# A change to a kernel

A Trainium2 kernel in Tile for eight cores. Each change is traced through the code before it is run; then its result is given, and at the end why.

## The inputs

From the reference program:

~~~python
kernel_name = 'mk_flamingo_gated_d1_seqx_r4_7cbdac'
~~~

The reference program's inputs, by name, type and shape, before any split over the cores:

~~~text
x: bfloat16 [4, 512, 256]
ctx_512: bfloat16 [4, 512, 128]
g_xattn: bfloat16 [1]
g_ffn: bfloat16 [1]
L0_xattn_Wk: bfloat16 [256, 256]
L0_xattn_bk: bfloat16 [256]
L0_xattn_Wq: bfloat16 [256, 256]
L0_xattn_bq: bfloat16 [256]
L0_xattn_Wv: bfloat16 [256, 256]
L0_xattn_bv: bfloat16 [256]
L0_xattn_Wck: bfloat16 [128, 256]
L0_xattn_bck: bfloat16 [256]
L0_xattn_Wcq: bfloat16 [256, 256]
L0_xattn_bcq: bfloat16 [256]
L0_xattn_Wcv: bfloat16 [128, 256]
L0_xattn_bcv: bfloat16 [256]
L0_xattn_Wp: bfloat16 [256, 256]
L0_xattn_bp: bfloat16 [256]
L0_ffn_router_w: bfloat16 [8, 256]
L0_ffn_w1: bfloat16 [8, 256, 512]
L0_ffn_w2: bfloat16 [8, 512, 256]
~~~

## The kernel

This version passes the check below.

~~~python
import numpy as np
import concourse.bass as bass
import concourse.tile as tile
from concourse import mybir
from concourse.kernels.custom_comms.mesh import tile_mesh_allgather_device
F32 = mybir.dt.float32
BF16 = mybir.dt.bfloat16
U32 = mybir.dt.uint32
ACTF = mybir.ActivationFunctionType
ALU = mybir.AluOpType
GROUPS = [list(range(8))]
def input_shard_spec():
    b = ("core_a", "core_b")
    return {"x": (b, None, None), "ctx_512": (b, None, None)}
def _consts():
    m = np.zeros((2, 128, 64), np.float32)
    for p in range(2):
        k = np.arange(128)[:, None]
        i = np.arange(64)[None, :]
        m[p] = (k <= 2 * i + p).astype(np.float32)
    m = np.concatenate([m, m], axis=2)
    ev = np.zeros((128, 2), np.float32)
    r = np.arange(128)
    ev[:, 0] = ((r // 16) % 2 == 0)
    ev[:, 1] = ((r // 16) % 2 == 1)
    io = np.tile(np.arange(8, dtype=np.float32)[None], (128, 1))
    misc = np.concatenate([ev, io, np.eye(128, dtype=np.float32)], axis=1)
    return m, misc
def kernel(tc, ins, outs):
    nc = tc.nc
    out = outs[0]
    pid = nc.partition_id()
    par = pid % 2
    mask_np, misc_np = _consts()
    mask_d = nc.inline_tensor(mask_np)
    misc_d = nc.inline_tensor(misc_np)
    x, ctx = ins["x"], ins["ctx_512"]
    W = {k[len("L0_xattn_"):]: v for k, v in ins.items() if k.startswith("L0_xattn_")}
    rw, w1, w2 = ins["L0_ffn_router_w"], ins["L0_ffn_w1"], ins["L0_ffn_w2"]
    from contextlib import ExitStack
    with ExitStack() as es:
        cst = es.enter_context(tc.tile_pool(name="cst", bufs=1))
        wk = es.enter_context(tc.tile_pool(name="wk", bufs=2))
        psA = es.enter_context(tc.tile_pool(name="psA", bufs=1, space=bass.MemoryType.PSUM))
        def T(shape, dt, name):
            return cst.tile(shape, dt, name=name)
        def WT(shape, dt, tag, bufs=2):
            return wk.tile(shape, dt, tag=tag, name=tag, bufs=bufs)
        pools = {}
        def PS():
            return pools["S"].tile([128, 2, 512], F32, tag="s", name="s")
        acc = psA.tile([128, 512], F32, name="acc")
        msc = psA.tile([128, 512], F32, name="msc")
        def PM(dt=F32):
            return msc if dt == F32 else msc.bitcast(dt)
        xs = T([128, 4, 256], BF16, "xs")
        xv = x[0].rearrange("(t p) c -> p t c", p=128)
        misc = T([128, 138], F32, "misc")
        cs = T([128, 4, 128], BF16, "cs")
        nc.sync.dma_start(xs[:, 0:2, :], xv[:, 0:2, :])
        nc.scalar.dma_start(misc[:], misc_d[:, :])
        nc.sync.dma_start(cs[:], ctx[0].rearrange("(t p) c -> p t c", p=128))
        eyef = misc[:, 10:138]
        wt, bt = {}, {}
        def loadw(n, eng):
            kk = W[n].shape[0] // 128
            t = T([128, kk, 256], BF16, "w_" + n)
            eng.dma_start(t[:], W[n].rearrange("(k p) o -> p k o", p=128))
            wt[n] = t
        def loadb(n, eng):
            t = T([128, 2], BF16, "b_" + n)
            eng.dma_start(t[:], W[n].rearrange("(c p) -> p c", p=128))
            bt[n] = t
        neghalf = T([128, 4], F32, "neghalf")
        gx = T([128, 2], BF16, "gx")
        nc.gpsimd.memset(neghalf[:], -0.5)
        for n in ("bcq", "bck", "bq", "bk"):
            loadb(n, nc.gpsimd)
        for i, n in enumerate(("g_xattn", "g_ffn")):
            nc.gpsimd.dma_start(gx[:, i:i + 1], ins[n][None, :].broadcast_to([128, 1]))
        loadw("Wck", nc.scalar)
        nc.sync.dma_start(xs[:, 2:4, :], xv[:, 2:4, :])
        loadw("Wcq", nc.sync)
        loadw("Wcv", nc.sync)
        loadw("Wk", nc.sync)
        loadw("Wq", nc.sync)
        loadw("Wv", nc.sync)
        loadw("Wp", nc.sync)
        xq = T([128, 2, 256], BF16, "xq")
        xqv = x[0].rearrange("(t i two) c -> i t two c", t=2, two=2)
        eyeb = T([128, 128], BF16, "eyeb")
        nc.vector.tensor_copy(eyeb[:], eyef)
        st = T([128, 4, 6], F32, "st")
        mv = T([128, 4, 2], F32, "mv")
        rs = T([128, 4], F32, "rs")
        rst = T([128, 4], F32, "rst")
        xn = T([128, 4, 256], BF16, "xn")
        xnT = T([128, 2, 512], BF16, "xnT")
        def ln1_stats(t):
            nc.vector.bn_stats(st[:, t, :], xs[:, t, :])
            nc.vector.bn_aggr(mv[:, t, :], st[:, t, :])
        def ln1_rstd(h):
            sl = slice(2 * h, 2 * h + 2)
            nc.vector.tensor_scalar(rs[:, sl], mv[:, sl, 1], 1e-5, None, ALU.add)
            nc.gpsimd.tensor_tensor(rst[:, sl], rs[:, sl], neghalf[:, sl], ALU.pow)
        def ln1_apply(t):
            nc.vector.tensor_scalar(xn[:, t, :], xs[:, t, :], mv[:, t, 0:1], rst[:, t:t + 1],
                                    ALU.subtract, ALU.mult)
        def ln1_T(h, pt):
            pt = pt.bitcast(BF16)[:, 0:512].rearrange("p (k f) -> p k f", k=2)
            for k in range(2):
                for t in range(2):
                    nc.tensor.transpose(pt[:, k, t * 128:(t + 1) * 128],
                                        xn[:, 2 * h + t, k * 128:(k + 1) * 128], eyeb[:])
            nc.vector.tensor_copy(xnT[:, :, h * 256:(h + 1) * 256], pt)
        xnq = xnT.rearrange("c k (i two) -> c k i two", two=2)
        kcT = T([128, 2, 512], BF16, "kcT")
        kT = T([128, 2, 512], BF16, "kT")
        qcm = T([128, 2, 2, 256], BF16, "qcm")
        qm = T([128, 2, 2, 256], BF16, "qm")
        va = {n: T([128, 4, 16, 17], BF16, "va_" + n) for n in ("v", "cv")}
        bf = {n: T([128, 2], F32, "bf_" + n) for n in ("bcq", "bck", "bq", "bk")}
        ev2 = T([128, 2, 256], BF16, "ev2")
        cT = T([128, 512], BF16, "cT")
        def mm_k(n, src, kk, c, k0, kn, pk):
            for k in range(kk):
                rhs = src[:, k, k0:k0 + kn] if kk == 2 else src[:, k0:k0 + kn]
                nc.tensor.matmul(pk, lhsT=wt[n][:, k, c * 128:(c + 1) * 128], rhs=rhs,
                                 start=(k == 0), stop=(k == kk - 1))
        def mm_q(n, c, q0, qn, pq):
            for k in range(2):
                nc.tensor.matmul(pq, lhsT=wt[n][:, k, c * 128:(c + 1) * 128],
                                 rhs=xnq[:, k, q0:q0 + qn, bass.ds(par, 1)],
                                 start=(k == 0), stop=(k == 1))
        def ev_q(bias, dst, c, q0, qn, pq):
            nc.vector.scalar_tensor_tensor(dst[:, c, :, q0:q0 + qn], pq[:, None, :].broadcast_to([128, 2, qn]),
                                           bias[:, c:c + 1], ev2[:, :, 0:qn], ALU.add, ALU.mult)
        def mm_v(n, src, kk, t0, pv):
            for d in range(2):
                for k in range(kk):
                    sl = slice((t0 + d) * 128, (t0 + d + 1) * 128)
                    nc.tensor.matmul(pv[:, d * 256:(d + 1) * 256], lhsT=src[:, k, sl] if kk == 2 else src[:, sl],
                                     rhs=wt[n][:, k, :], start=(k == 0), stop=(k == kk - 1))
        def vsplit(pv):
            return pv.rearrange("p (t h d) -> p t h d", t=2, d=16)
        ps0 = [T([128, 4, 256], BF16, f"p0_{i}") for i in range(4)]
        ps1 = [T([128, 2, 512], BF16, f"p1_{i}") for i in range(4)]
        pcs = [T([128, 2, 512], BF16, f"pc_{i}") for i in range(4)]
        mask = T([128, 1, 128], BF16, "mask")
        class Unit:
            pass
        def heads2(u):
            c, i = divmod(u, 4)
            ha = 8 * c + (0, 4, 1, 5)[i]
            return ha, ha + 2
        def mk(kind, t, u):
            U = Unit()
            U.kind, U.t, U.u = kind, t, u
            if kind == "c":
                U.heads = heads2(u)
                U.ksrc, U.qsrc, U.v = kcT, qcm, "cv"
                U.blocks = [(j, j * 128, t * 128, 128, j * 128) for j in range(4)]
                U.P = pcs[u % 4]
            elif t == 0:
                U.heads = tuple(4 * u + d for d in range(4))
                U.ksrc, U.qsrc, U.v = kT, qm, "v"
                U.blocks = [(1, 0, 64, 64, 0), (0, 64, 0, 128, 128)]
                U.P = ps0[u % 4]
            else:
                U.heads = heads2(u)
                U.ksrc, U.qsrc, U.v = kT, qm, "v"
                U.blocks = [(3, 0, 192, 64, 0), (2, 64, 128, 128, 128), (0, 192, 128, 128, 256),
                            (1, 320, 128, 128, 384)]
                U.P = ps1[u % 4]
            return U
        def S_ops(U):
            if not hasattr(U, "s"):
                U.s = PS()
            nh = len(U.heads)
            res = []
            for b in range(2):
                ops = []
                hs = U.heads[b:b + 1] if nh == 2 else U.heads[2 * b:2 * b + 2]
                for d, h in enumerate(hs):
                    c, hh = divmod(h, 8)
                    s, eo = divmod(hh, 2)
                    for (j, o, q0, qn, _) in U.blocks:
                        base = o + d * 256
                        ops.append((U.s[:, b, base:base + qn],
                                    U.ksrc[32 * s:32 * s + 32, c, j * 128:(j + 1) * 128],
                                    U.qsrc[32 * s:32 * s + 32, c, eo, q0:q0 + qn]))
                res.append(ops)
            return res
        def S_emit(us):
            lists = []
            for U in us:
                lists += S_ops(U)
            n = max(len(l) for l in lists)
            for i in range(n):
                for l in lists:
                    if i < len(l):
                        nc.tensor.matmul(l[i][0], lhsT=l[i][1], rhs=l[i][2], start=True, stop=True)
        def E_emit(U, last=False):
            if U.kind == "c":
                nc.scalar.activation(U.P[:], U.s[:], ACTF.Exp, scale=0.25)
                return
            if U.t == 0:
                nc.scalar.activation(U.P[:, :, 64:256],
                                     U.s.rearrange("p b (d f) -> p (b d) f", f=256)[:, :, 0:192],
                                     ACTF.Exp, scale=0.25)
                n = 4
            else:
                nc.scalar.activation(U.P[:, :, 64:512], U.s[:, :, 0:448], ACTF.Exp, scale=0.25)
                n = 2
            eng = nc.vector if U.t == 0 or last else nc.gpsimd
            eng.tensor_tensor(U.P[:, :, 64:192], U.P[:, :, 64:192],
                                             mask[:].broadcast_to([128, n, 128]), ALU.mult)
        def PV_emit(U):
            for d, h in enumerate(U.heads):
                n = len(U.blocks)
                for i, (j, _, _, _, po) in enumerate(U.blocks):
                    o = U.a0 + (h % 8) * 17
                    nc.tensor.matmul(acc[:, o:o + 17], lhsT=U.P[:, d, po:po + 128],
                                     rhs=va[U.v][:, j, h, :], start=(i == 0), stop=(i == n - 1))
        def norm(a0, hf, dst):
            av = acc[:, a0:a0 + 136].rearrange("p (h d) -> p h d", d=17)
            r = WT([128, 8, 1], F32, "rden")
            nc.vector.reciprocal(r[:], av[:, :, 16:17])
            nc.vector.tensor_tensor(dst[:, hf * 128:hf * 128 + 128].rearrange("p (h d) -> p h d", d=16),
                                    av[:, :, 0:16], r[:].broadcast_to([128, 8, 16]), ALU.mult)
        st2 = T([128, 2, 6], F32, "st2")
        mv2 = T([128, 2, 2], F32, "mv2")
        x1 = T([128, 2, 256], F32, "x1")
        gates = T([128, 2, 8], F32, "gates")
        x2T = T([128, 2, 2, 128], BF16, "x2T")
        ycT = T([128, 2, 2, 128], BF16, "ycT")
        hpre = T([128, 8, 512], BF16, "hpre")
        tg = T([128, 2], F32, "tg")
        bvs = T([128, 2], F32, "bvs")
        xres = T([128, 2, 256], F32, "xres")
        rwT = T([128, 2, 8], F32, "rwT")
        bpb = T([128, 256], BF16, "bpb")
        rws = T([8, 256], BF16, "rws")
        yN = {(k, t): T([128, 256], BF16, f"yN{k}{t}") for k in "cs" for t in range(2)}
        yT = T([128, 2, 2, 128], BF16, "yT")
        def cross_T(t):
            py = PM(BF16)[:, 0:256].rearrange("p (k f) -> p k f", k=2)
            for k in range(2):
                nc.tensor.transpose(py[:, k, :], yN["c", t][:, k * 128:(k + 1) * 128], eyeb[:])
            for k in range(2):
                nc.vector.tensor_scalar(ycT[:, t, k, :], py[:, k, :], bvs[:, k:k + 1], None, ALU.add)
        def self_T(t, k):
            py = PM(BF16)[:, 0:128]
            nc.tensor.transpose(py, yN["s", t][:, k * 128:(k + 1) * 128], eyeb[:])
            nc.vector.tensor_tensor(yT[:, t, k, :], py, ycT[:, t, k, :], ALU.add)
        xn2 = T([128, 2, 256], F32, "xn2")
        x2f = T([128, 2, 2, 128], F32, "x2f")
        def mid_p(t):
            pa = PM()[:, 0:256]
            for k in range(2):
                nc.tensor.matmul(pa, lhsT=yT[:, t, k, :], rhs=wt["Wp"][:, k, :], start=(k == 0), stop=(k == 1))
            nc.vector.scalar_tensor_tensor(x1[:, t, :], pa, tg[:, 0:1], xres[:, t, :], ALU.mult, ALU.add)
            nc.vector.bn_stats(st2[:, t, :], x1[:, t, :])
            nc.vector.bn_aggr(mv2[:, t, :], st2[:, t, :])
            r0 = WT([128, 2], F32, "r0")
            nc.vector.tensor_scalar(r0[:, 0:1], mv2[:, t, 1:2], 1e-5, None, ALU.add)
            nc.gpsimd.tensor_tensor(r0[:, 1:2], r0[:, 0:1], neghalf[:, 0:1], ALU.pow)
            nc.vector.tensor_scalar(xn2[:, t, :], x1[:, t, :], mv2[:, t, 0:1], r0[:, 1:2], ALU.subtract, ALU.mult)
        def mid_T(t):
            px = PM()[:, 0:256].rearrange("p (k f) -> p k f", k=2)
            for k in range(2):
                nc.tensor.transpose(px[:, k, :], xn2[:, t, k * 128:(k + 1) * 128], eyef)
            nc.vector.tensor_copy(x2T[:, t, :, :], px)
            nc.vector.tensor_copy(x2f[:, t, :, :], px)
        def router(t):
            pl = PM()[:, 0:8]
            for k in range(2):
                nc.tensor.matmul(pl, lhsT=x2f[:, t, k, :], rhs=rwT[:, k, :], start=(k == 0), stop=(k == 1))
            lg = WT([128, 8], F32, "lg")
            nc.vector.tensor_copy(lg[:], pl)
            mx = WT([128, 8], F32, "mx")
            ix = WT([128, 8], U32, "ix")
            nc.vector.max_with_indices(mx[:], ix[:], lg[:])
            ixf = WT([128, 2], F32, "ixf")
            nc.vector.tensor_copy(ixf[:], ix[:, 0:2])
            d = WT([128, 4], F32, "d")
            nc.vector.tensor_tensor(d[:, 0:1], mx[:, 0:1], mx[:, 1:2], ALU.subtract)
            return ixf, d
        def router_b(t, ixf, d):
            nc.scalar.activation(d[:, 1:2], d[:, 0:1], ACTF.Tanh, scale=0.5)
            hg = WT([128, 2], F32, "hg")
            nc.vector.tensor_scalar(hg[:, 0:1], d[:, 1:2], 0.5, 0.5, ALU.mult, ALU.add)
            nc.vector.tensor_scalar(hg[:, 1:2], d[:, 1:2], -0.5, 0.5, ALU.mult, ALU.add)
            nc.vector.tensor_scalar(hg[:], hg[:], tg[:, 1:2], None, ALU.mult)
            gb = WT([128, 2, 8], F32, "gb")
            for s in range(2):
                nc.vector.tensor_scalar(gb[:, s, :], misc[:, 2:10], ixf[:, s:s + 1], hg[:, s:s + 1],
                                        ALU.is_equal, ALU.mult)
            nc.vector.tensor_tensor(gates[:, t, :], gb[:, 0, :], gb[:, 1, :], ALU.add)
        def w1_mm(t, e, ph):
            for f in range(4):
                for k in range(2):
                    nc.tensor.matmul(ph[:, f * 128:(f + 1) * 128],
                                     lhsT=w1s[e][:, k, f * 128:(f + 1) * 128], rhs=x2T[:, t, k, :],
                                     start=(k == 0), stop=(k == 1))
        def w2_mm(e, hT, po, c0=0, cn=256):
            for f in range(4):
                nc.tensor.matmul(po, lhsT=hT[:, f * 128:(f + 1) * 128], rhs=w2s[e][:, f, c0:c0 + cn],
                                 start=(f == 0), stop=(f == 3))
        o_t = [T([128, 256], BF16, f"o{t}") for t in range(2)]
        ya = [[T([128, 256], F32, f"ya{t}_{i}") for i in range(2)] for t in range(2)]
        yacc = {}
        def comb(t, e, po, c0=0, cn=256):
            sl = slice(c0, c0 + cn)
            src = yacc.get((t, c0), x1[:, t, sl])
            dst = o_t[t][:, sl] if e == 7 else ya[t][e % 2][:, sl]
            nc.vector.scalar_tensor_tensor(dst, po, gates[:, t, e:e + 1], src, ALU.mult, ALU.add)
            yacc[t, c0] = dst
        every = [T([128, 8, 256], BF16, f"every{t}") for t in range(2)]
        def send(t, n, c0=0, cn=256):
            tile_mesh_allgather_device(tc, every[t][:, :, c0:c0 + cn], o_t[t][:, c0:c0 + cn], "R p f -> S p R f",
                                       replica_groups=GROUPS, stream=n)
            if c0 + cn == 256:
                ov = out.rearrange("b (t i p) c -> t i b (p c)", t=2, p=2)
                nc.sync.dma_start(ov[t], every[t].rearrange("i (b p) c -> i b (p c)", p=2))
        ET = mybir.EngineType
        with tc.manual_schedule(engines={ET.Activation, ET.PE, ET.DVE, ET.Pool}):
            psP = tc.tile_pool(name="psP", bufs=6, space=bass.MemoryType.PSUM)
            pp = psP.__enter__()
            def PP():
                return pp.tile([128, 512], F32, tag="pp", name="pp")
            nc.scalar.preload_act_table(ACTF.Exp)
            ln1_stats(0)
            ln1_stats(1)
            ln1_rstd(0)
            nc.gpsimd.tensor_copy(ev2[:], misc[:, 0:2, None].broadcast_to([128, 2, 256]))
            for n in ("bck", "bcq", "bq", "bk"):
                nc.vector.tensor_copy(bf[n][:], bt[n][:])
            pt = PP().bitcast(BF16)[:, 0:512]
            for t in range(4):
                nc.tensor.transpose(pt[:, t * 128:(t + 1) * 128], cs[:, t, :], eyeb[:])
            nc.scalar.copy(cT[:], pt)
            for c in range(2):
                pk = PP()
                mm_k("Wck", cT, 1, c, 0, 512, pk[:])
                nc.scalar.activation(kcT[:, c, :], pk[:], ACTF.Identity, bias=bf["bck"][:, c:c + 1])
            ln1_stats(2)
            ln1_apply(0)
            ln1_apply(1)
            ln1_stats(3)
            ln1_rstd(1)
            ln1_T(0, PP())
            for t in (0, 2):
                pv = PP()
                mm_v("Wcv", cT, 1, t, pv)
                nc.scalar.copy(va["cv"][:, t:t + 2, :, 0:16], vsplit(pv))
            for c in range(2):
                pq = PP()
                mm_q("Wcq", c, 0, 128, pq[:, 0:128])
                ev_q(bf["bcq"], qcm, c, 0, 128, pq[:, 0:128])
            ln1_apply(2)
            ln1_apply(3)
            w1s, w2s = [], []
            for e in range(8):
                a = T([128, 2, 512], BF16, f"w1_{e}")
                if e == 0:
                    nc.vector.memset(a[0:1, 0, 0:1], 0.0)
                nc.sync.dma_start(a[:], w1[e].rearrange("(k p) f -> p k f", p=128))
                w1s.append(a)
            for e in range(8):
                b = T([128, 4, 256], BF16, f"w2_{e}")
                nc.sync.dma_start(b[:], w2[e].rearrange("(k p) f -> p k f", p=128))
                w2s.append(b)
            nc.gpsimd.dma_start(mask[:], mask_d[bass.ds(par, 1), :, :].rearrange("o p f -> p o f"))
            nc.gpsimd.dma_start(xq[:], xqv[:, :, bass.ds(par, 1), :].rearrange("i t o c -> i t (o c)"))
            nc.gpsimd.memset(va["cv"][:, :, :, 16:17], 1.0)
            loadb("bv", nc.gpsimd)
            loadb("bcv", nc.gpsimd)
            nc.gpsimd.dma_start(bpb[:], W["bp"][None, :].broadcast_to([128, 256]))
            nc.gpsimd.dma_start(rws[:], rw[:, :])
            nc.gpsimd.memset(va["v"][:, :, :, 16:17], 1.0)
            for t_ in ps0 + ps1:
                nc.gpsimd.memset(t_[:, :, 0:64], 0.0)
            psP.__exit__(None, None, None)
            pools["S"] = es.enter_context(tc.tile_pool(name="psS", bufs=3, space=bass.MemoryType.PSUM,
                                                       reuse_waits="tile"))
            order = [("c", 0, range(8)), ("s", 0, range(4)), ("c", 1, range(8)), ("s", 1, range(8))]
            abase = {("c", 0, 0): 0, ("c", 0, 1): 136, ("s", 0, 0): 272, ("s", 0, 1): 0, ("c", 1, 0): 136,
                     ("c", 1, 1): 272, ("s", 1, 0): 0, ("s", 1, 1): 136}
            units = []
            for kind, t, us in order:
                n = 4 if (kind, t) == ("s", 0) else 8
                for u in us:
                    U = mk(kind, t, u)
                    U.hf = u // (n // 2)
                    U.end = u % (n // 2) == n // 2 - 1
                    U.a0 = abase[kind, t, U.hf]
                    units.append(U)
            N = len(units)
            S_emit(units[0:2])
            def f_v(t):
                pv = PM()
                mm_v("Wv", xnT, 2, t, pv)
                nc.vector.tensor_copy(va["v"][:, t:t + 2, :, 0:16], vsplit(pv))
            def f_k(c):
                pk = PM()
                mm_k("Wk", xnT, 2, c, 0, 512, pk[:])
                nc.vector.tensor_scalar(kT[:, c, :], pk[:], bf["bk"][:, c:c + 1], None, ALU.add)
            def f_q(c):
                pq = PM()[:, 0:256]
                mm_q("Wq", c, 0, 256, pq)
                ev_q(bf["bq"], qm, c, 0, 256, pq)
            def f_qc1(c):
                pq = PM()[:, 0:128]
                mm_q("Wcq", c, 128, 128, pq)
                ev_q(bf["bcq"], qcm, c, 128, 128, pq)
            def f_res():
                nc.scalar.activation(tg[:], gx[:], ACTF.Tanh)
                nc.vector.tensor_tensor(bvs[:], bt["bv"][:], bt["bcv"][:], ALU.add)
                bps = T([128, 256], F32, "bps")
                nc.vector.tensor_scalar(bps[:], bpb[:], tg[:, 0:1], None, ALU.mult)
                for t in range(2):
                    nc.vector.tensor_tensor(xres[:, t, :], xq[:, t, :], bps[:], ALU.add)
            def f_rw():
                prw = PM(BF16)[:, 0:16].rearrange("p (k e) -> p k e", k=2)
                for k in range(2):
                    nc.tensor.transpose(prw[:, k, :], rws[:, k * 128:(k + 1) * 128], eyeb[0:8, 0:8])
                nc.vector.tensor_copy(rwT[:], prw)
            rt = {}
            def f_ra(t):
                rt[t] = router(t)
            def f_rb(t):
                router_b(t, *rt[t])
            def f_w1(e):
                ph = PM()
                w1_mm(0, e, ph)
                nc.vector.tensor_copy(hpre[:, e, :], ph[:])
            L = lambda f, *a: (lambda: f(*a))
            NW = 4
            fills = {
                0: ([], [L(f_k, 0)]),
                1: ([L(f_q, 0)], []),
                2: ([L(f_k, 1)], []),
                3: ([L(f_q, 1)], [L(f_v, 0)]),
                4: ([L(f_v, 2)], [L(f_qc1, 0)]),
                5: ([L(f_res)], [L(f_qc1, 1)]),
                6: ([L(cross_T, 0)], [L(self_T, 0, 0)]),
                7: ([L(self_T, 0, 1)], [L(mid_p, 0)]),
                8: ([], [L(f_rw)]),
                9: ([L(mid_T, 0)], []),
                10: ([L(f_w1, 0)], [L(f_ra, 0)]),
                11: ([L(cross_T, 1)], [L(f_w1, 1)]),
                12: ([L(f_rb, 0)], [L(f_w1, 2)]),
                13: ([], [L(self_T, 1, 0)]),
            }
            def PV(i):
                U = units[i]
                PV_emit(U)
                if U.end:
                    norm(U.a0, U.hf, yN[U.kind, U.t])
            units[2].s = PS()
            ln1_T(1, units[2].s[:, 0, :])
            for i in range(0, N, 2):
                before, after = fills[i // 2]
                E_emit(units[i])
                for f in before:
                    f()
                if i > 1:
                    PV(i - 2)
                E_emit(units[i + 1], i + 2 == N)
                if i + 2 < N:
                    S_emit(units[i + 2:i + 4])
                if i > 0:
                    PV(i - 1)
                for f in after:
                    f()
            PV(N - 2)
            PV(N - 1)
            f_w1(3)
            hT = {}
            for e in range(0, NW, 2):
                h = WT([128, 2, 512], BF16, "hT0", 4)
                nc.scalar.activation(h[:], hpre[:, e:e + 2, :], ACTF.Gelu)
                hT[0, e], hT[0, e + 1] = h[:, 0, :], h[:, 1, :]
            pos = {}
            def w2pair(t, e):
                pos[t, e] = PS()
                for d in range(2):
                    w2_mm(e + d, hT[t, e + d], pos[t, e][:, d, 0:256])
            def combs(t, e):
                for d in range(2):
                    comb(t, e + d, pos[t, e][:, d, 0:256])
            phs = {}
            def w1one(t, e):
                if e % 2 == 0:
                    phs[t] = PS()
                w1_mm(t, e, phs[t][:, e % 2, :])
            def gelu(t, e):
                h = WT([128, 2, 512], BF16, "hT%d" % t, 4)
                nc.scalar.activation(h[:], phs[t][:], ACTF.Gelu)
                hT[t, e], hT[t, e + 1] = h[:, 0, :], h[:, 1, :]
            def w1pair(t, e):
                w1one(t, e)
                w1one(t, e + 1)
                gelu(t, e)
            def w2half(e, hf):
                pos[1, e] = PS()
                for d in range(2):
                    w2_mm(e + d, hT[1, e + d], pos[1, e][:, d, 0:128], hf * 128, 128)
            def combh(e, hf):
                for d in range(2):
                    comb(1, e + d, pos[1, e][:, d, 0:128], hf * 128, 128)
            self_T(1, 1)
            w1one(0, 4)
            mid_p(1)
            w1one(0, 5)
            gelu(0, 4)
            w1pair(0, 6)
            mid_T(1)
            w2pair(0, 0)
            combs(0, 0)
            w1pair(1, 0)
            f_ra(1)
            w2pair(0, 2)
            combs(0, 2)
            w1pair(1, 2)
            f_rb(1)
            w2pair(0, 4)
            combs(0, 4)
            w2pair(0, 6)
            combs(0, 6)
            send(0, 0)
            w1pair(1, 4)
            w2half(0, 0)
            combh(0, 0)
            w1pair(1, 6)
            w2half(2, 0)
            combh(2, 0)
            w2half(4, 0)
            combh(4, 0)
            w2half(6, 0)
            combh(6, 0)
            send(1, 1, 0, 128)
            for e in (0, 2, 4, 6):
                w2half(e, 1)
                combh(e, 1)
            send(1, 2, 128, 128)
~~~

## The check

Each version is built for the chip and then run in the instruction-level simulator with its race detector on. The run must end, and the outputs must be finite and agree with the reference within bounds. A version can fail by a data race, a semaphore race, a deadlock, NaN or inf, wrong values, a read of memory that it has not written, or a refusal by the build. The simulator fills memory that was never written with NaN and refuses most reads of bytes that still belong to an earlier tile. Tile gives a tile its slot at its first write; tiles of one tag take their slots in the order in which the code first writes them, while other ready work may be reordered; a deadlock over slots is found when the kernel is built.

## Change 1, to the kernel above

~~~diff
--- before.py
+++ after.py
@@ -76,8 +76,6 @@
         nc.gpsimd.memset(neghalf[:], -0.5)
         for n in ("bcq", "bck", "bq", "bk"):
             loadb(n, nc.gpsimd)
-        for i, n in enumerate(("g_xattn", "g_ffn")):
-            nc.gpsimd.dma_start(gx[:, i:i + 1], ins[n][None, :].broadcast_to([128, 1]))
         loadw("Wck", nc.scalar)
         nc.sync.dma_start(xs[:, 2:4, :], xv[:, 2:4, :])
         loadw("Wcq", nc.sync)
@@ -212,7 +210,7 @@
             else:
                 nc.scalar.activation(U.P[:, :, 64:512], U.s[:, :, 0:448], ACTF.Exp, scale=0.25)
                 n = 2
-            eng = nc.vector if U.t == 0 or last else nc.gpsimd
+            eng = nc.vector if U.t == 0 or U.u > 5 else nc.gpsimd
             eng.tensor_tensor(U.P[:, :, 64:192], U.P[:, :, 64:192],
                                              mask[:].broadcast_to([128, n, 128]), ALU.mult)
         def PV_emit(U):
@@ -243,14 +241,14 @@
         rws = T([8, 256], BF16, "rws")
         yN = {(k, t): T([128, 256], BF16, f"yN{k}{t}") for k in "cs" for t in range(2)}
         yT = T([128, 2, 2, 128], BF16, "yT")
-        def cross_T(t):
-            py = PM(BF16)[:, 0:256].rearrange("p (k f) -> p k f", k=2)
+        def cross_T(t, ps):
+            py = ps.bitcast(BF16)[:, 0:256].rearrange("p (k f) -> p k f", k=2)
             for k in range(2):
                 nc.tensor.transpose(py[:, k, :], yN["c", t][:, k * 128:(k + 1) * 128], eyeb[:])
             for k in range(2):
                 nc.vector.tensor_scalar(ycT[:, t, k, :], py[:, k, :], bvs[:, k:k + 1], None, ALU.add)
-        def self_T(t, k):
-            py = PM(BF16)[:, 0:128]
+        def self_T(t, k, ps):
+            py = ps.bitcast(BF16)[:, 0:128]
             nc.tensor.transpose(py, yN["s", t][:, k * 128:(k + 1) * 128], eyeb[:])
             nc.vector.tensor_tensor(yT[:, t, k, :], py, ycT[:, t, k, :], ALU.add)
         xn2 = T([128, 2, 256], F32, "xn2")
@@ -334,7 +332,7 @@
             ln1_stats(1)
             ln1_rstd(0)
             nc.gpsimd.tensor_copy(ev2[:], misc[:, 0:2, None].broadcast_to([128, 2, 256]))
-            for n in ("bck", "bcq", "bq", "bk"):
+            for n in ("bck", "bcq"):
                 nc.vector.tensor_copy(bf[n][:], bt[n][:])
             pt = PP().bitcast(BF16)[:, 0:512]
             for t in range(4):
@@ -344,20 +342,24 @@
                 pk = PP()
                 mm_k("Wck", cT, 1, c, 0, 512, pk[:])
                 nc.scalar.activation(kcT[:, c, :], pk[:], ACTF.Identity, bias=bf["bck"][:, c:c + 1])
-            ln1_stats(2)
-            ln1_apply(0)
-            ln1_apply(1)
-            ln1_stats(3)
-            ln1_rstd(1)
-            ln1_T(0, PP())
-            for t in (0, 2):
+            def vc(t):
                 pv = PP()
                 mm_v("Wcv", cT, 1, t, pv)
                 nc.scalar.copy(va["cv"][:, t:t + 2, :, 0:16], vsplit(pv))
+            ln1_apply(0)
+            ln1_apply(1)
+            ln1_stats(2)
+            ln1_T(0, PP())
+            vc(0)
+            ln1_stats(3)
+            ln1_rstd(1)
             for c in range(2):
                 pq = PP()
                 mm_q("Wcq", c, 0, 128, pq[:, 0:128])
                 ev_q(bf["bcq"], qcm, c, 0, 128, pq[:, 0:128])
+            vc(2)
+            for n in ("bq", "bk"):
+                nc.vector.tensor_copy(bf[n][:], bt[n][:])
             ln1_apply(2)
             ln1_apply(3)
             w1s, w2s = [], []
@@ -374,6 +376,8 @@
             nc.gpsimd.dma_start(mask[:], mask_d[bass.ds(par, 1), :, :].rearrange("o p f -> p o f"))
             nc.gpsimd.dma_start(xq[:], xqv[:, :, bass.ds(par, 1), :].rearrange("i t o c -> i t (o c)"))
             nc.gpsimd.memset(va["cv"][:, :, :, 16:17], 1.0)
+            for i, n in enumerate(("g_xattn", "g_ffn")):
+                nc.gpsimd.dma_start(gx[:, i:i + 1], ins[n][None, :].broadcast_to([128, 1]))
             loadb("bv", nc.gpsimd)
             loadb("bcv", nc.gpsimd)
             nc.gpsimd.dma_start(bpb[:], W["bp"][None, :].broadcast_to([128, 256]))
@@ -402,18 +406,19 @@
                 pv = PM()
                 mm_v("Wv", xnT, 2, t, pv)
                 nc.vector.tensor_copy(va["v"][:, t:t + 2, :, 0:16], vsplit(pv))
-            def f_k(c):
-                pk = PM()
-                mm_k("Wk", xnT, 2, c, 0, 512, pk[:])
-                nc.vector.tensor_scalar(kT[:, c, :], pk[:], bf["bk"][:, c:c + 1], None, ALU.add)
-            def f_q(c):
-                pq = PM()[:, 0:256]
-                mm_q("Wq", c, 0, 256, pq)
-                ev_q(bf["bq"], qm, c, 0, 256, pq)
-            def f_qc1(c):
-                pq = PM()[:, 0:128]
-                mm_q("Wcq", c, 128, 128, pq)
-                ev_q(bf["bcq"], qcm, c, 128, 128, pq)
+            def f_k(h):
+                pk = PM().rearrange("p (c f) -> p c f", c=2)
+                for c in range(2):
+                    mm_k("Wk", xnT, 2, c, h * 256, 256, pk[:, c, :])
+                for c in range(2):
+                    nc.vector.tensor_scalar(kT[:, c, h * 256:h * 256 + 256], pk[:, c, :], bf["bk"][:, c:c + 1],
+                                            None, ALU.add)
+            def f_q(n, dst, h):
+                pq = PM()[:, 0:256].rearrange("p (c f) -> p c f", c=2)
+                for c in range(2):
+                    mm_q("W" + n[1:], c, h * 128, 128, pq[:, c, :])
+                for c in range(2):
+                    ev_q(bf[n], dst, c, h * 128, 128, pq[:, c, :])
             def f_res():
                 nc.scalar.activation(tg[:], gx[:], ACTF.Tanh)
                 nc.vector.tensor_tensor(bvs[:], bt["bv"][:], bt["bcv"][:], ALU.add)
@@ -422,7 +427,7 @@
                 for t in range(2):
                     nc.vector.tensor_tensor(xres[:, t, :], xq[:, t, :], bps[:], ALU.add)
             def f_rw():
-                prw = PM(BF16)[:, 0:16].rearrange("p (k e) -> p k e", k=2)
+                prw = scratch().bitcast(BF16)[:, 0:16].rearrange("p (k e) -> p k e", k=2)
                 for k in range(2):
                     nc.tensor.transpose(prw[:, k, :], rws[:, k * 128:(k + 1) * 128], eyeb[0:8, 0:8])
                 nc.vector.tensor_copy(rwT[:], prw)
@@ -436,47 +441,59 @@
                 w1_mm(0, e, ph)
                 nc.vector.tensor_copy(hpre[:, e, :], ph[:])
             L = lambda f, *a: (lambda: f(*a))
-            NW = 4
+            NW = 2
+            cur = [0]
+            def scratch():
+                if cur[0] + 2 < N:
+                    U = units[cur[0] + 2]
+                    if not hasattr(U, "s"):
+                        U.s = PS()
+                    return U.s[:, 0, :]
+                return PS()[:, 0, :]
+            def f_ct(t):
+                cross_T(t, scratch())
+            def f_st(t, k):
+                self_T(t, k, scratch())
             fills = {
                 0: ([], [L(f_k, 0)]),
-                1: ([L(f_q, 0)], []),
-                2: ([L(f_k, 1)], []),
-                3: ([L(f_q, 1)], [L(f_v, 0)]),
-                4: ([L(f_v, 2)], [L(f_qc1, 0)]),
-                5: ([L(f_res)], [L(f_qc1, 1)]),
-                6: ([L(cross_T, 0)], [L(self_T, 0, 0)]),
-                7: ([L(self_T, 0, 1)], [L(mid_p, 0)]),
-                8: ([], [L(f_rw)]),
-                9: ([L(mid_T, 0)], []),
-                10: ([L(f_w1, 0)], [L(f_ra, 0)]),
-                11: ([L(cross_T, 1)], [L(f_w1, 1)]),
-                12: ([L(f_rb, 0)], [L(f_w1, 2)]),
-                13: ([], [L(self_T, 1, 0)]),
+                1: ([], [L(f_q, "bq", qm, 0)]),
+                2: ([], [L(f_v, 0)]),
+                3: ([], [L(f_q, "bcq", qcm, 1)]),
+                4: ([L(f_rw)], [L(ln1_T, 1, msc)]),
+                5: ([L(f_ct, 0)], [L(f_q, "bq", qm, 1)]),
+                6: ([L(f_st, 0, 0)], [L(f_k, 1)]),
+                7: ([L(f_st, 0, 1)], [L(mid_p, 0)]),
+                8: ([], [L(f_v, 2)]),
+                9: ([], [L(mid_T, 0)]),
+                10: ([], [L(f_w1, 0)]),
+                11: ([L(f_ct, 1)], [L(f_w1, 1)]),
+                12: ([], [L(f_ra, 0)]),
+                13: ([L(f_st, 1, 0)], []),
             }
             def PV(i):
                 U = units[i]
                 PV_emit(U)
                 if U.end:
                     norm(U.a0, U.hf, yN[U.kind, U.t])
-            units[2].s = PS()
-            ln1_T(1, units[2].s[:, 0, :])
             for i in range(0, N, 2):
+                cur[0] = i
                 before, after = fills[i // 2]
                 E_emit(units[i])
                 for f in before:
                     f()
                 if i > 1:
                     PV(i - 2)
-                E_emit(units[i + 1], i + 2 == N)
+                E_emit(units[i + 1])
                 if i + 2 < N:
                     S_emit(units[i + 2:i + 4])
                 if i > 0:
                     PV(i - 1)
                 for f in after:
                     f()
+                if i == 8:
+                    f_res()
             PV(N - 2)
             PV(N - 1)
-            f_w1(3)
             hT = {}
             for e in range(0, NW, 2):
                 h = WT([128, 2, 512], BF16, "hT0", 4)
@@ -510,11 +527,13 @@
             def combh(e, hf):
                 for d in range(2):
                     comb(1, e + d, pos[1, e][:, d, 0:128], hf * 128, 128)
-            self_T(1, 1)
-            w1one(0, 4)
+            w1one(0, 2)
+            self_T(1, 1, msc)
+            w1one(0, 3)
+            gelu(0, 2)
             mid_p(1)
-            w1one(0, 5)
-            gelu(0, 4)
+            f_rb(0)
+            w1pair(0, 4)
             w1pair(0, 6)
             mid_T(1)
             w2pair(0, 0)
~~~

### Trace

1. The diff, in order.
 - The `gx` DMAs move later on the Pool queue.
 - `E_emit`: the mask multiply goes to DVE when `U.t == 0 or U.u > 5`. It touches `U.P` and `mask`.
 - `cross_T` and `self_T` take a PSUM argument in place of `msc`.
 - The `bq`/`bk` bias casts move after the second `vc`.
 - The prologue is reordered: `vc(0)`, the `Wcq` projection, then `vc(2)`, all on tag `pp`.
 - `f_k`, `f_q` are split by token half `h` instead of channel half `c`. `f_qc1` becomes `f_q("bcq", qcm, 1)`.
 - `f_rw` uses `scratch()`. `NW` goes from 4 to 2. `scratch`, `f_ct`, `f_st` are new, on tag `s`.
 - The `fills` table is rewritten.
 - `units[2].s = PS()` and `ln1_T(1, ...)` before the loop are deleted. `ln1_T(1, msc)` enters fill 4.
 - `f_res()` runs at the end of trip `i == 8`.
 - The tail takes `w1one(0, 2)`, `w1one(0, 3)`, `f_rb(0)` and drops `f_w1(3)`.

2. The `gx` move. The only reader is `f_res`, `nc.scalar.activation(tg[:], gx[:], ACTF.Tanh)`, called at the end of trip 8. The DMAs are still in the text before the loop, so the read depends on both columns. This closes.

3. Prologue. The `pp` tiles are now `pt`, two `pk`, `ln1_T(0)`, `vc(0)`, two `pq`, `vc(2)`: eight tiles over six slots, each evacuated right after its matmuls. `ln1_T(0)` reads `xn[:, 0:2]`, written by `ln1_apply(0)` and `(1)` before it. It writes `xnT[:, :, 0:256]`. `mm_q("Wcq", c, 0, 128, ...)` reads `xnq` rows 0 to 127, which are tokens 0 to 255. `ln1_apply(2)` and `(3)` need `rst[:, 2:4]` from `ln1_rstd(1)`, which precedes them. `bf["bq"]` and `bf["bk"]` are first read inside the loop. The prologue closes, but it leaves `xnT[:, :, 256:512]` unwritten.

4. Unit numbering: c0 is 0 to 7, s0 is 8 to 11, c1 is 12 to 19, s1 is 20 to 27, so N = 28 and fill index is i/2, 0 to 13. In trip i the S matmuls of units i+2 and i+3 are emitted, and PV of i-2 and i-1.

5. Fill 0, `f_k(0)`: `mm_k("Wk", xnT, 2, c, 0, 256, pk[:, c, :])`. It reads tokens 0 to 255, which are written. Each `c` takes 256 fp32 of `msc`, so both fit the 2 KiB bank. The group of c=0 is finished before the group of c=1 begins, so the later `start` clearing the bank's bits loses no partial sum (the Trainium skill's PSUM page says only bits are cleared and the data stays). `kT[:, :, 0:256]` results. s0 needs blocks j=0 and 1, exactly that half, first at trip 6.

6. Fill 1, `f_q("bq", qm, 0)`: `"W" + n[1:]` gives `Wq`; rows 0 to 127, tokens 0 to 255. It yields `qm[..., 0:128]`, the range s0 reads. Fill 2, `f_v(0)`: tokens 0 to 255 and `va["v"][:, 0:2]`, first read by PV(8) in trip 10. Both close.

7. Fill 3, `f_q("bcq", qcm, 1)`, in trip 6. Which tokens does it read? `mm_q("W" + n[1:], c, h * 128, 128, ...)` with h=1 gives q0=128, qn=128. The operand is `rhs=xnq[:, k, q0:q0 + qn, bass.ds(par, 1)]`, rows i = 128 to 255. With `xnq = xnT.rearrange("c k (i two) -> c k i two", two=2)`, row i is column 2i+par of `xnT`: columns 256 to 511. Who writes those?

8. The only writer of `xnT` is `nc.vector.tensor_copy(xnT[:, :, h * 256:(h + 1) * 256], pt)` in `ln1_T`. Columns 256 to 511 need h=1. The call before the loop, `ln1_T(1, units[2].s[:, 0, :])`, is deleted. The remaining call is `4: ([L(f_rw)], [L(ln1_T, 1, msc)])`, in the after list of fill 4, trip 8. Fill 3 runs in trip 6, a full trip earlier.

9. Could scheduling repair this? The block is `manual_schedule` for PE and DVE, and dependencies follow the code's order: the earlier read and later write form a write-after-read, which makes the DVE copy wait for the matmul. So the matmul always reads before the write. There is no race, since the pair is ordered, but in the wrong direction. `xnT` sits in `cst` with its own allocation, and its second half has had no bytes written.

10. Consequence: matmul of fill 3 takes never-written SBUF as its moving operand, which the simulator holds as NaN. `ev_q` would carry it into `qcm[:, :, :, 128:256]`. Units 12 to 19 have t=1 and q0=128, and their S is first emitted in trip 10 from that half. No later call rewrites it, so the damage would also reach the outputs.

11. Remaining fills. Fill 4's `f_rw` calls `scratch()` with cur=8: `units[10].s` is taken early and later reused by `S_emit` through `hasattr`, so order of first writes is kept. Three `s` slots cover units 8 or 9 in use and unit 10; the slot's former owner, unit 7, was exponentiated in trip 6. Fill 5 `f_ct(0)` follows PV(7) (trip 8) and `f_res`. Fill 6 `f_st(0, 0)` follows PV(9) of trip 10; fill 7 `f_st(0, 1)` follows PV(11) of trip 12. Fill 5 `bq` h=1, fill 6 `f_k(1)` and fill 8 `f_v(2)` follow `ln1_T(1)`; s1 starts with S(20) in trip 18 and PV(20) in trip 22.

12. Later: `f_ct(1)` in trip 22 follows PV(19) of trip 20. `f_st(1, 0)` in trip 26 follows PV(23) of trip 24, and `scratch` there takes a fresh `PS()`, since 28 is not below 28. With `NW = 2`, `hpre` 0 and 1 come from fills 10 and 11, and experts 2 and 3 come from `w1one` and `gelu(0, 2)`. `f_ra(0)` (fill 12) follows `mid_T(0)`, and `f_rb(0)` precedes `combs(0, 0)`. The mask multiply on DVE has SBUF operands only. These close.

13. Forecast: one fault, certain on every schedule: `f_q("bcq", qcm, 1)` in fill 3 reads `xnT[:, :, 256:512]` before `ln1_T(1, msc)` in fill 4 writes it. The root event is a read of memory never written; NaN in the output is its downstream face and the nearest alternative label.

Verdict before the run: it reads memory that it has not written, or goes out of bounds (chance of passing: 3 in 100).

### Result

The version read memory that it had not written, or went out of bounds.

~~~text
concourse.bass_interp.WorkerFailure: Worker process crashed during simulation: 1 (exit code 1), 2 (exit code 1), 3 (exit code 1), 4 (exit code 1), 5 (exit code 1), 6 (exit code 1), 7 (exit code 1), 8 (exit code 1)
Worker 1 raised RuntimeError: Attempt to read data for sbuf tensor xnT_154 (id: 29) accessed memory that's uninitialized
(The other workers' errors are in this exception's `raised`, and on stderr.)
~~~

## Trying a fix

Steps 7 to 9 hold: the uninitialized tensor `xnT_154` (id 29), reported by worker 1, is the `xnT` whose columns 256 to 511 fill 3 reads. All 8 workers crashed. Swapping the two late calls supplies the write in trip 6 and the read in trip 8.

~~~diff
--- before.py
+++ after.py
@@ -459,6 +459,6 @@
                 1: ([], [L(f_q, "bq", qm, 0)]),
                 2: ([], [L(f_v, 0)]),
-                3: ([], [L(f_q, "bcq", qcm, 1)]),
-                4: ([L(f_rw)], [L(ln1_T, 1, msc)]),
+                3: ([], [L(ln1_T, 1, msc)]),
+                4: ([L(f_rw)], [L(f_q, "bcq", qcm, 1)]),
                 5: ([L(f_ct, 0)], [L(f_q, "bq", qm, 1)]),
                 6: ([L(f_st, 0, 0)], [L(f_k, 1)]),
~~~

`ln1_T(1, msc)` needs only `xn[:, 2:4]`, written before the loop, and fills `xnT` ahead of every late-half reader. The upper half of `qcm` lands at the end of trip 8, before S of unit 12 in trip 10. No slot or byte is added, and each trip still uses `msc` once. The remaining risk is a second fault in the moved `scratch()` calls or the tail, which a recount of their slots and producers does not show. Chance of passing: 90 in 100.

The patched version passed the check.

The run confirms that the swap removes the uninitialized read and that no second fault stops the check; the patched version was not run on a chip. It cures the fault, since the write now precedes the read, and gives up only the change's placement of two calls. The message names the tensor but neither the columns nor the instruction; that exchanging only these two entries removes the error ties it to the read in fill 3. The forecast's "each trip still uses `msc` once" is false: trip 26 has only `f_st(1, 0)`, on `scratch()`.

## Why change 1 failed

The deciding rule is the checker's, stated under "The check": a version can fail by a read of memory that it has not written, as the matmul's read of `xnT` is here. The order of write and read comes from the code. Before the change, `ln1_T(1, units[2].s[:, 0, :])` before the loop protected these lines. A chip would be harmed too: the matmul would take whatever SBUF held, giving wrong cross-attention queries. That was not run.

The trace in hindsight. The forecast was right. Steps 7 and 8 decided it, and step 9 rightly found the write ordered after the read.

Step 11 is loose in "units 8 or 9 in use and unit 10": at `f_rw` in trip 8 units 8 and 9 both hold slots, unit 10 taking the third. Its conclusion survives, as unit 7 was exponentiated in trip 6. Step 9's claim about dependencies under `manual_schedule` rests on code not printed; the message settles that bytes of `xnT` were read before any write of them. The patched version bears out steps 5, 6, 11 and 12, for the simulator only.

To carry over. When fill-in work is regrouped or a producer moves, list for each call the bytes it reads and check that their writer is called before it, whether ahead of the loop, in an earlier entry or earlier in the same entry.
